# A change to a kernel

A Trainium2 kernel in raw Bass. Each change is traced through the code before it is run; then its result is given, and at the end why.

## The inputs

From the reference program:

~~~python
kernel_name = 'mk_seq_preln_d1_jaxref_r4_c3c013'
~~~

The reference program's inputs, by name, type and shape:

~~~text
L0_attn_x: float32 [4, 2048, 512]
L0_attn_time_maa_k: float32 [1, 1, 512]
L0_attn_time_maa_v: float32 [1, 1, 512]
L0_attn_time_maa_r: float32 [1, 1, 512]
L0_attn_time_maa_g: float32 [1, 1, 512]
L0_attn_time_decay: float32 [32, 1]
L0_attn_time_faaaa: float32 [32, 1]
L0_attn_Wr: float32 [512, 512]
L0_attn_Wk: float32 [512, 512]
L0_attn_Wv: float32 [512, 512]
L0_attn_Wg: float32 [512, 512]
L0_attn_Wo: float32 [512, 512]
L0_attn_gamma: float32 [512]
L0_attn_beta: float32 [512]
L0_ffn_W0: float32 [2048, 512]
L0_ffn_bias0: float32 [2048]
L0_ffn_W1: float32 [512, 2048]
L0_ffn_bias1: float32 [512]
~~~

## The kernel

This version passes the check below. Parts that the changes do not touch are left out, as marked.

~~~python
from contextlib import ExitStack
import numpy as np
import concourse.bass as bass
from concourse import mybir
F32, F16, I32, U16 = mybir.dt.float32, mybir.dt.float16, mybir.dt.int32, mybir.dt.uint16
ALU = mybir.AluOpType
ACT = mybir.ActivationFunctionType
AX = mybir.AxisListType
P = 128
C = 512
H, N = 32, 16
G = C // P
HID = 2048
Q = 64
BT, NT = 256, 2
# ... lines 16 to 31 left out
def rsqrt_step(eng, k, done, at, x, y, t):
# ... lines 33 to 36 left out
    elif k == 1:
        op = eng.tensor_scalar(y.bitcast(I32), t.bitcast(I32), -1.0, float(RSQRT_MAGIC), ALU.mult, ALU.add)
    elif k % 3 == 2:
        op = eng.tensor_tensor(t, y, y, ALU.mult)
    elif k % 3 == 0:
# ... lines 42 to 45 left out
PASSES = ((0, 0), (0, 1), (1, 0))
STACK_PER = 16 * 3
STEADY = 3
# ... lines 49 to 55 stand in the diff
SQRT_BIAS = 0x1FC00000
POW2_PER = 7
def piece(n, place):
    return PIECES * n + PREPARED_AT[n].index(place) if n < 2 and place in PREPARED_AT[n] else None
def rows(t):
    return slice(P * t, P * t + P)
def by_head(ap):
    return ap.rearrange("p (h d) -> p h d", h=H)
def program(nc, ctx, a, consts, x, out, wd, nb):
    def sb(name, shape, dt=F32, own=ctx):
        return own.enter_context(nc.sbuf_tensor(name, shape, dt))
    def ps(name, shape, dt=F32):
        return ctx.enter_context(nc.psum_tensor(name, shape, dt))
    def sem(name):
        return ctx.enter_context(nc.semaphore(name))
# ... lines 71 to 76 left out
    ident = sb("ident", [P, P])
    WT = sb("WT", [P, 5, 2, G, C], F16)
    rho = sb("rho", [P, 5])
# ... lines 80 to 109 left out
    mix = sb("mix", [P, 2, 2, G, BT], F16)
    B = ps("B", [P, C])
# ... lines 112 to 117 stand in the diff
    s_stash = [sem(f"s_stash{t}") for t in range(PIECES)]
    s_psq, s_pm, s_pall, s_pscl, s_ptr, s_phi, s_plo = (
        sem(f"s_{v}") for v in ("psq", "pm", "pall", "pscl", "ptr", "phi", "plo"))
    s_ones = sem("s_ones")
    s_xr = [sem(f"s_xr{t}") for t in range(2)]
    s_vbd = [sem(f"s_vbd{t}") for t in range(NT)]
    s_w = [sem(f"s_w{t}") for t in range(RING)]
    s_e0, s_n, s_x, s_t = (sem(f"s_{v}") for v in ("e0", "n", "x", "t"))
    s_bn, s_va, s_rs, s_mean, s_xn, s_X, s_xT, s_carry, s_dx, s_mix, s_mh, s_ml = (
        sem(f"s_{v}") for v in ("bn", "va", "rs", "mean", "xn", "X", "xT", "carry", "dx", "mix", "mh", "ml"))
    s_xw, s_xwT = sem("s_xw"), sem("s_xwT")
    s_yw, s_ywT = sem("s_yw"), sem("s_ywT")
    s_pK, s_pR, s_pG, s_pV, s_kh, s_kl, s_rh, s_rl = (
        sem(f"s_{v}") for v in ("pK", "pR", "pG", "pV", "kh", "kl", "rh", "rl"))
    s_vh, s_vl, s_vw, s_vwh, s_vwl, s_kN, s_tg, s_gT = (
        sem(f"s_{v}") for v in ("vh", "vl", "vw", "vwh", "vwl", "kN", "tg", "gT"))
    s_sc, s_am, s_ah, s_al, s_av, s_in, s_kv, s_km, s_S, s_wsf, s_Sh, s_Sl, s_yi, s_y = (
        sem(f"s_{v}") for v in ("sc", "am", "ah", "al", "av", "in", "kv", "km", "S", "wsf", "Sh", "Sl", "yi", "y"))
    s_ylo = sem("s_ylo")
    s_sq, s_gs, s_gn, s_yn, s_yT, s_af, s_yg, s_ygh, s_ygl, s_Wo, s_x1, s_zero = (
        sem(f"s_{v}") for v in ("sq", "gs", "gn", "yn", "yT", "af", "yg", "ygh", "ygl", "Wo", "x1", "zero"))
    s_fbn, s_xh, s_fx, s_up, s_h, s_dn, s_e, s_o = (
        sem(f"s_{v}") for v in ("fbn", "xh", "fx", "up", "h", "dn", "e", "o"))
# ... lines 141 to 153 left out
    def of_rows(first, last):
        return slice(int(first > ROWS), 1 + int(last == LATER))
# ... lines 156 to 161 left out
        at = of_rows(first, last)
# ... lines 163 to 166 left out
    def dve_power_half(eng, n, k):
# ... lines 168 to 172 left out
        at = slice(EDGES[first], EDGES[last + 1])
        rsqrt_step(eng, k, s_rs, powers(n), rs_a[:, at], rs_r[:, at], rs_t[:, at])
    def dve_last_powers(eng, kind):
# ... lines 176 to 179 left out
        at = slice(EDGES[kind], EDGES[kind + 1])
# ... lines 181 to 183 left out
        at = of_rows(*has(n))
        eng.wait_ge(s_rs, powers(n) + RSQRT_STEPS)
        eng.scalar_tensor_tensor(out=rs_n[:, at, :], in0=mv[:, at, :, 0], scalar=-1.0,
                                 in1=rs_r[:, :].rearrange("p (k c) -> p k c", k=2)[:, at, 0:NT],
                                 op0=ALU.mult, op1=ALU.mult).then_inc(s_mean, 1)
    def dve_dx(eng, n):
        eng.wait_ge(s_xT, NT * (n + 1))
        eng.wait_ge(s_carry, n + 1)
        eng.tensor_tensor(dx[:, :, :], xnT[:, :, 0:BT], xnT[:, :, 1:BT + 1], ALU.subtract).then_inc(s_dx, 1)
# ... lines 193 to 208 left out
    def act_xT(eng, n):
# ... lines 210 to 213 left out
        for t in range(NT):
            eng.wait_ge(s_X, NT * n + t + 1)
            src = T32 if t else B[:, :]
            eng.activation(xnT[:, :, 1 + P * t:1 + P * t + P], src.rearrange("p (g t) -> p g t", g=G),
                           ACT.Copy).then_inc(s_xT, 1)
# ... lines 219 to 230 left out
    def act_x_join(eng, n):
# ... lines 232 to 235 left out
        src = x_wordsT.rearrange("p (h t g k) -> p h g t k", h=2, t=NT, g=G)
        dst = halves(xnT[:, :, 1:BT + 1]).rearrange("p g (t k) h -> p h g t k", t=NT)
        for h in range(2):
            eng.activation(dst[:, h], src[:, h], ACT.Copy).then_inc(s_xT, 1)
    def act_mix_hi(eng, n, m):
# ... lines 241 to 243 left out
        elif due(2 * n):
            eng.wait_ge((s_pV, s_pG)[m], 2 * n)
        eng.activation(mix[:, m % 2, 0, :, :], mixf[:, m % 2, :, :], ACT.Copy).then_inc(s_mh, 1)
    def mix_lo(eng, n, m):
        eng.wait_ge(s_mh, 4 * n + m + 1)
        eng.tensor_tensor(mix[:, m % 2, 1, :, :], mixf[:, m % 2, :, :], mix[:, m % 2, 0, :, :],
                          ALU.subtract).then_inc(s_ml, 1)
    def pe_X(eng, n, t):
        eng.wait_ge(s_xn, NT * n + t + 1)
        dst = T32 if t else B
        for g in range(G):
            tr = eng.transpose(dst[:, rows(g)], xa[:, t, rows(g)], ident[:, :])
        tr.then_inc(s_X, 1)
# ... lines 257 to 274 left out
    def act_piece_square(eng, n, j, squares):
        q = PIECES * n + j
        eng.wait_ge(s_raw[j], 16 * (n + 1))
        if due(q):
            eng.wait_ge(s_psq, q)
        eng.activation(squares, raw_piece(j), ACT.Square, accum_out=f_sum[:, q:q + 1]).then_inc(s_psq, 1)
    def dve_power(eng, k, done, at, most, root, scale):
        if k > 0:
            eng.wait_ge(done, at + k)
        if k == 0:
            op = eng.tensor_scalar(root, most, 1e-24, None, ALU.max)
        elif k == 1:
            op = eng.tensor_scalar(root.bitcast(I32), root.bitcast(I32), 1, None, ALU.logical_shift_right)
        elif k == 2:
            op = eng.tensor_scalar(root.bitcast(I32), root.bitcast(I32), 1.0, float(SQRT_BIAS), ALU.mult, ALU.add)
        elif k == 3:
            op = eng.tensor_scalar(root.bitcast(I32), root.bitcast(I32), EXP_BITS, None, ALU.bitwise_and)
        elif k == 4:
            op = eng.reciprocal(scale, root)
        elif k == 5:
            op = eng.tensor_scalar(scale, scale, KS, None, ALU.mult)
# ... lines 296 to 308 stand in the diff
        mine = tabs[:, 3 * Q + 2:3 * Q + 10]
        ep = sb("ep", [P, NT * 8], F32, own)
        up = sb("up", [P, NT * 8], F32, own)
        un = sb("un", [P, H], F32, own)
        en = sb("en", [P, H], F32, own)
# ... lines 314 to 325 stand in the diff
            return 16 * G if u in (K_, R_) else 16
        def load(eng, u):
            if u in (K_, R_):
                source = weights[u].rearrange("(b q e) c -> b e q c", b=G, q=4)
                for b in range(G):
                    eng.dma_start(raw[:, u, b, :], source[b]).then_inc(landed[u], 16)
            else:
                eng.dma_start(raw[:, u, :, :], weights[u].rearrange("(b p) c -> p b c", p=P)).then_inc(landed[u], 16)
        def act_square(eng, u):
            eng.wait_ge(landed[u], full(u))
            if due(ORDER.index(u)):
# ... lines 337 to 356 stand in the diff
                eng.activation(WT[:, u, 0, 2 * half:2 * half + 2, :], tp[at % 3], ACT.Identity,
                               scale=scl[:, u:u + 1]).then_inc(s_hi, 1)
# ... lines 359 to 368 stand in the diff
                eng.activation(wmask[:, q, :], dist, ACT.Exp, scale=ep[:, q:q + 1]).then_inc(s_x, 1)
        def act_fades(eng):
# ... lines 371 to 374 left out
        def dve_ep(eng):
            eng.wait_ge(s_e0, 1)
            for p in range(2):
                half = slice(Q * p, Q * p + Q)
                eng.tensor_scalar(ep[half, :], en[half, p:H:2], -1.0, None, ALU.mult).then_inc(s_ep, 1)
        def dve_exponents(eng):
            eng.wait_ge(s_tab, 48)
            eng.tensor_scalar(wb[:, :], en[:, :], ages[:, 0:1], None, ALU.mult).then_inc(s_n, 1)
            eng.tensor_scalar(wk[:, :], en[:, :], ages[:, 1:2], None, ALU.mult).then_inc(s_n, 1)
            for p in range(2):
                half = slice(Q * p, Q * p + Q)
# ... lines 386 to 396 left out
        def dve_tables_rest(eng):
# ... lines 398 to 406 left out
            eng.memset(flag[:, :], 1.0).then_inc(s_t, 1)
            eng.wait_ge(s_t, 7)
# ... lines 409 to 414 stand in the diff
            eng.wait_ge(s_t, 10)
            eng.reciprocal(gn_eps[:, :], gn_eps[:, :]).then_inc(s_t, 1)
# ... lines 417 to 420 left out
            eng.tensor_scalar(half_rho_g[:, :], rho[:, G_:G_ + 1], 0.5 / KS, None, ALU.mult).then_inc(s_t, 1)
            eng.tensor_tensor(out_scale[:, :], rho[:, G_:G_ + 1], rho[:, O_:O_ + 1], ALU.mult).then_inc(s_t, 1)
# ... lines 423 to 425 left out
        with nc.Block() as block:
            @block.sync
            def _(eng):
                eng.dma_start(xa[:, :, :], x_rows(x, 0)).then_inc(s_xa, 16)
                eng.dma_start(ident[:, :], consts["ident"]).then_inc(s_ident, 16)
                load(eng, K_)
# ... lines 432 to 434 left out
                load(eng, R_)
                eng.dma_start(centring[:, :], consts["centring"]).then_inc(s_const, 16)
                for u in (V_, G_, O_):
# ... lines 438 to 443 left out
                              allow_slow_non_contiguous=True).then_inc(s_b, 16)
                eng.dma_start(b1[:, :], a["L0_ffn_bias1"].partition_broadcast(P)).then_inc(s_b, 16)
# ... lines 446 to 471 stand in the diff
                eng.dma_start(tabs[:, :], consts["tabs"]).then_inc(s_tab, 16)
                eng.dma_start(un[:, :], bonus.rearrange("h o -> (h o)").partition_broadcast(P)).then_inc(s_tab, 16)
# ... lines 474 to 478 left out
                eng.wait_ge(s_tab, 48)
                eng.activation(en[:, :], en[:, :], ACT.Exp).then_inc(s_e0, 1)
                act_exps(eng, 0)
                act_square(eng, K_)
                act_norm(eng, 0)
                act_exps(eng, 1)
                act_xT(eng, 0)
                act_hi(eng, K_)
# ... lines 487 to 507 stand in the diff
                    dve_stats(eng, 0, t)
                dve_ep(eng)
                for t in range(NT):
                    dve_mean_var(eng, 0, t)
                dve_row_var(eng, -1)
                for k in range(RSQRT_STEPS):
                    dve_power_half(eng, -1, k)
# ... lines 515 to 538 stand in the diff
    rT = sb("rT", [P, 2, G, BT], F16)
    kx = sb("kx", [P, 4, G, BT], F16)
    rx = sb("rx", [P, 4, G, BT], F16)
# ... lines 542 to 558 left out
    f_bn = sb("f_bn", [P, NT, 6])
    xh = sb("xh", [P, NT, C], F16)
# ... lines 561 to 567 stand in the diff
    y_wordsT = y[:, :, :].rearrange("p t c -> p (t c)").bitcast(U16)
    def gate_at(n, half):
# ... lines 570 to 576 left out
    def pe_piece_mean(eng, k):
        eng.wait_ge(s_ones, 1)
        eng.wait_ge(s_kl, 2 * k + 2)
        if k == 0:
            eng.wait_ge(s_psq, PIECES)
            sums = f_sum[:, 0:PIECES]
        else:
            eng.wait_ge(s_pm, 1)
            sums = f_most[:, :]
        eng.matmul(piece_mean[:, 0:1] if k else piece_mean, mean_of, sums, start=True, stop=True).then_inc(s_pall, 1)
    def dve_piece_most(eng):
        eng.wait_ge(s_psq, 2 * PIECES)
        eng.tensor_reduce(f_most[:, :], f_sum[:, PIECES:2 * PIECES], AX.X, ALU.max).then_inc(s_pm, 1)
    def dve_piece_scale(eng, k):
        eng.wait_ge(s_pall, k + 1)
        at = slice(PIECES, PIECES + 1) if k else slice(0, PIECES)
        most = piece_mean[:, 0:1] if k else piece_mean
        for i in range(POW2_PER):
            dve_power(eng, i, s_pscl, POW2_PER * k, most, f_rho[:, at], f_scl[:, at])
    def piece_scale(q):
        k = q // PIECES
        at = q if q < PIECES else PIECES
        return f_scl[:, at:at + 1], POW2_PER * k + POW2_PER - 1
    def pe_prepare(eng, n, place):
        q = piece(n, place)
        if q is None:
            return
        j = q % PIECES
# ... lines 605 to 610 stand in the diff
                    src = raw_piece(j)[:, C * i + P * b:C * i + P * b + P]
                else:
                    src = raw_piece(j)[:, 2 * P * b + P * i:2 * P * b + P * i + P]
                tr = eng.transpose(F[:, i, rows(b)], src, ident[:, :])
        tr.then_inc(s_ptr, 1)
    def act_prepare(eng, n, place):
# ... lines 617 to 623 left out
        eng.activation(parts_of(q % PIECES)[:, :, 0:C], F[:, :, :], ACT.Identity, scale=scale).then_inc(s_phi, 1)
    def dve_prepare(eng, n, place):
# ... lines 626 to 632 left out
        eng.scalar_tensor_tensor(out=parts[:, :, C:2 * C], in0=F[:, :, :], scalar=scale, in1=parts[:, :, 0:C],
                                 op0=ALU.mult, op1=ALU.subtract).then_inc(s_plo, 1)
# ... lines 635 to 638 left out
    def pe_project_T(eng, out, w, n, m, half):
        for gg in range(2):
            g = 2 * half + gg
            for i, (a, b) in enumerate(PASSES):
                for kk in range(G):
                    mm = eng.matmul(out[:, gg * BT:(gg + 1) * BT], WT[:, w, a, kk, rows(g)],
# ... lines 645 to 649 left out
    def pe_K(eng, n, half):
        if due(n):
            eng.wait_ge(s_am, 8 * (n - 1) + 7 + half)
        pe_project_T(eng, sc[:, half, :], K_, n, 0, half).then_inc(s_pK, 1)
    def pe_R(eng, n, half):
        if half == 0:
            if due(n - 1):
                eng.wait_ge(s_x1, NT * (n - 1))
            pe_project_T(eng, B, R_, n, 1, 0).then_inc(s_pR, 1)
        else:
            if due(NT * n):
                eng.wait_ge(s_y, NT * n)
            pe_project_T(eng, T32, R_, n, 1, 1).then_inc(s_pR, 1)
# ... lines 663 to 668 stand in the diff
                                start=(i == 0 and kk == 0), stop=(i == 2 and kk == G - 1))
        mm.then_inc(s_pV, 1)
    def pe_yT(eng, n):
# ... lines 672 to 676 left out
        if n == 1:
            eng.wait_ge(s_pscl, POW2_PER + 1)
        for t in range(NT):
            eng.wait_ge(s_yn, NT * p + t + 1)
            for g in range(G):
                tr = eng.transpose(sc[:, t, rows(g)], y[:, t, rows(g)], ident[:, :])
            tr.then_inc(s_yT, 1)
    def pe_scores(eng, n, c):
# ... lines 685 to 691 left out
        for x in range(2):
            if c:
                eng.wait_ge(s_am, 8 * n + 2 * (c - 1) + x + 1)
            for gg in range(2):
                g = 2 * x + gg
                for q in range(4):
                    for p in range(2):
                        head = slice(Q * p, Q * p + Q)
# ... lines 700 to 724 left out
    def pe_from_state(eng, n, t):
# ... lines 726 to 730 left out
        for g in range(G):
            for i, (a, b) in enumerate(PASSES):
                for cc in range(2):
                    at = P * t + Q * cc
                    mm = eng.matmul(Y[Q * cc:Q * cc + Q, 1, rows(g)], rT[:, a, g, at:at + Q],
                                    Shl[:, cc, b, rows(g)], start=(i == 0), stop=(i == 2))
                    if g == G - 1 and i == 2:
                        mm.then_inc(s_in, 1)
    def pe_kv(eng, n, t, ahead):
        if t == 0:
            if ahead:
                eng.wait_ge(s_xT, NT * (n + 2))
# ... lines 743 to 751 left out
        for g in range(G):
            for i, (a, b) in enumerate(PASSES):
                for cc in range(2):
                    part = slice(Q * cc, Q * cc + Q)
                    dst = Y[:, 1, rows(g)] if cc else T32[:, rows(g)]
                    mm = eng.matmul(dst, kN[part, a, g, t, :], vw[part, t, b, rows(g)],
# ... lines 758 to 760 left out
    def pe_G(eng, n, half, ahead):
        if half == 0:
            pe_mixed(eng, n, 3)
            eng.wait_ge(s_rl, 2 * n + 1)
            if ahead:
                eng.wait_ge(s_xT, NT * (n + 1) + 1)
        else:
            eng.wait_ge(s_gT, 2 * n + 1)
        pe_project_T(eng, B, G_, n, 3, half).then_inc(s_pG, 1)
    def pe_Wo(eng, n, t):
# ... lines 771 to 779 left out
        for i, (a, b) in enumerate(PASSES):
            for kk in range(G):
                mm = eng.matmul(B[:, :], yg[:, a, kk, rows(t)], WT[:, O_, b, kk, :],
                                start=(i == 0 and kk == 0), stop=(i == 2 and kk == G - 1))
        mm.then_inc(s_Wo, 1)
    def up_place(f, j):
        return Y[:, j % 2, :] if f >= nb - 2 else F[:, j % 2, :]
    def pe_up(eng, n, j):
        f = n - 2
        use = UNITS * f + j
        eng.wait_ge(s_w[use % RING], 16 * (use // RING + 1))
        if j == 0:
            eng.wait_ge(s_fx, 16 * (f + 1))
        if j >= 2:
            eng.wait_ge(s_h, NH * f + 2 * (j - 2) + 2)
        elif f == nb - 2:
            eng.wait_ge(s_y, NT * nb)
        elif f == nb - 1:
            eng.wait_ge(s_h, NH * f)
        elif due(f):
            eng.wait_ge(s_e, NT * (f - 1) + j + 1)
        else:
            eng.wait_ge(s_plo, 2 * PIECES)
        for i in range(2):
            for a in range(2):
                for kk in range(G):
                    mm = eng.matmul(up_place(f, j)[:, i * BT:(i + 1) * BT],
                                    ring[:, use % RING, i, a * C + kk * P:a * C + (kk + 1) * P], xT[:, :, kk, :],
                                    start=(kk == 0 and a == 0), stop=(kk == G - 1 and a == 1))
        mm.then_inc(s_up, 1)
    LAST_PARTS = ((0, 0, C, 2), (1, 0, C // 2, 1), (1, C // 2, C // 2, 1))
    def last_place(t, at, width):
        return sc[:, 0, 0:width] if at else F[:, t, at:at + width]
    def pe_last_down(eng):
        f = nb - 1
        eng.wait_ge(s_h, NH * nb)
        for t, at, width, count in LAST_PARTS:
            for j in range(4, 8):
# ... lines 818 to 820 left out
                for i in range(2):
                    k = 2 * j + i
                    for a in range(2):
                        mm = eng.matmul(last_place(t, at, width), hT[:, k, rows(t)],
# ... lines 825 to 827 left out
    def pe_down_of_last(eng, j):
# ... lines 829 to 832 left out
        for i in range(2):
            k = 2 * j + i
            for t, at, width, _ in LAST_PARTS:
# ... lines 836 to 839 left out
                for a in range(2):
                    mm = eng.matmul(last_place(t, at, width), hT[:, k, rows(t)],
# ... lines 842 to 844 left out
    def pe_down(eng, f, j):
# ... lines 846 to 852 left out
        for i in range(2):
            k = 2 * j + i
            for t in range(NT):
                if k == 0 and f == nb - 2:
                    eng.wait_ge(s_e, NT * (f - 1) + t + 1)
                elif k == 0:
                    eng.wait_ge(s_h, NH * (f + 1) - 2 * (NT - 1 - t))
                for a in range(2):
                    mm = eng.matmul(F[:, t, :], hT[:, k, rows(t)], ring[:, use % RING, i, a * C:(a + 1) * C],
                                    start=(k == 0 and a == 0), stop=(k == NH - 1 and a == 1))
        mm.then_inc(s_dn, 1)
    def pe_next_X(eng, n):
        eng.wait_ge(s_rl, 2 * n + 1)
        pe_X(eng, n + 1, 0)
        eng.wait_ge(s_rl, 2 * n + 2)
        pe_X(eng, n + 1, 1)
    def pe_after_attention(eng, n):
        for j in range(4, 8):
            pe_down(eng, n - 3, j)
# ... lines 872 to 880 stand in the diff
    def pe_step(eng, n):
        att_n, tail, ff, ahead, late = in_step(n)
# ... lines 883 to 891 left out
        if late:
# ... lines 893 to 895 left out
        if late:
# ... lines 897 to 900 left out
        if late:
            pe_down(eng, n - 3, 6)
        if att_n:
            pe_R(eng, n, 1)
            pe_prepare(eng, n, "R1")
# ... lines 906 to 917 stand in the diff
        if att_n:
            pe_V(eng, n, 1)
            pe_prepare(eng, n, "V1")
        if ff:
            pe_up(eng, n, 1)
        if tail and not y_by_dma(n - 1):
            pe_yT(eng, n)
        if ff:
            pe_up(eng, n, 2)
        if att_n:
            pe_prepare(eng, n, "X1")
        if ff:
            pe_up(eng, n, 3)
# ... lines 931 to 935 left out
        if ff:
            pe_up(eng, n, 4)
# ... lines 938 to 940 left out
        if ff:
            pe_up(eng, n, 5)
# ... lines 943 to 945 left out
        if ff:
            pe_up(eng, n, 6)
# ... lines 948 to 952 left out
        if ff:
            pe_up(eng, n, 7)
# ... lines 955 to 958 left out
        if ff:
# ... lines 960 to 963 left out
        if ff:
# ... lines 965 to 967 left out
        if ff:
# ... lines 969 to 972 left out
        if ff:
            pe_down(eng, n - 2, 3)
    def dve_lo(eng, projected, dst, half):
        g2 = slice(2 * half, 2 * half + 2)
        return eng.scalar_tensor_tensor(out=dst[:, 1, g2, :], in0=projected.rearrange("p (g t) -> p g t", g=2),
                                        scalar=1.0 / KS, in1=dst[:, 0, g2, :], op0=ALU.mult, op1=ALU.subtract)
    def dve_K_lo(eng, n, half):
        eng.wait_ge(s_kh, 2 * n + half + 1)
        dve_lo(eng, sc[:, half, :], kT, half).then_inc(s_kl, 1)
    def dve_R_lo(eng, n, half):
        eng.wait_ge(s_rh, 2 * n + half + 1)
        dve_lo(eng, T32 if half else B[:, :], rT, half).then_inc(s_rl, 1)
# ... lines 985 to 994 left out
        at = NT + H * t
        eng.tensor_tensor(by_head(y[:, t, :]), by_head(y[:, t, :]),
                          rs_r[:, at:at + H].unsqueeze(2).to_broadcast([P, H, N]), ALU.mult).then_inc(s_yn, 1)
    def dve_gated(eng, n):
        eng.wait_ge(s_af, G * (n + 1))
        for half in range(2):
            g2 = slice(2 * half, 2 * half + 2)
            eng.tensor_tensor(ygT[:, g2, :], ygT[:, g2, :], gT[:, gate_at(n, half), :, :], ALU.mult).then_inc(s_yg, 1)
    def dve_residual(eng, n, t):
        eng.wait_ge(s_xr[n % 2], 16 * (n // 2 + 1))
        eng.wait_ge(s_Wo, NT * n + t + 1)
        eng.scalar_tensor_tensor(out=x1[:, n % 2, t, :], in0=B[:, :], scalar=out_scale[:, 0:1],
# ... lines 1007 to 1031 left out
    def dve_weights_lo(eng, n, c):
        for x in range(2):
            eng.wait_ge(s_ah, 8 * n + 2 * c + x + 1)
            eng.tensor_tensor(att[:, c % 2, 1, C * x:C * x + C], att32[:, x, :], att[:, c % 2, 0, C * x:C * x + C],
                              ALU.subtract).then_inc(s_al, 1)
    def dve_state(eng, n, c):
        eng.wait_ge(s_kv, NCH * n + c + 1)
        dst = kv[:, :].rearrange("p (g c) -> p g c", g=G)
        src = (Y[:, 1, :] if c % 2 else T32).rearrange("p (g c) -> p g c", g=G)
        mask = headmask[:, :].unsqueeze(1).to_broadcast([P, G, P])
        if c < NCH - 1:
            eng.tensor_tensor(dst, src, mask, ALU.mult).then_inc(s_km, 1)
# ... lines 1044 to 1061 left out
        at = gate_at(n, half)
        eng.scalar_tensor_tensor(out=gT[:, at, :, :], in0=gT[:, at, :, :], scalar=1.0,
                                 in1=B[:, :].rearrange("p (g t) -> p g t", g=2),
                                 op0=ALU.add, op1=ALU.mult).then_inc(s_gT, 1)
    def dve_take_y(eng, n, t):
# ... lines 1067 to 1076 left out
        dst = y[:, t, :].rearrange("p (k q d) -> p k q d", k=2, q=8)
        sums = yi[:, :].rearrange("p (k q d) -> p k q d", k=2, q=8)
        eng.tensor_tensor(sums, halves[:, :, :, 1, :], sums, ALU.add).then_inc(s_ylo, 1)
        eng.wait_ge(s_ylo, NT * n + t + 1)
        eng.tensor_tensor(dst, halves[:, :, :, 0, :], sums, ALU.add).then_inc(s_y, 1)
# ... lines 1082 to 1098 left out
        for i, (t, at, width, count) in enumerate(LAST_PARTS):
# ... lines 1100 to 1133 left out
        for half in range(2):
# ... lines 1135 to 1190 left out
    def dve_step(eng, n):
        att_n, tail, ff, ahead, late = in_step(n)
# ... lines 1193 to 1204 left out
            for _ in range(min(count, len(mixes))):
                dve_mix(eng, n, *mixes.pop(0))
# ... lines 1207 to 1212 stand in the diff
            if tail:
                dve_variance(eng, n - 1, 1)
            if ahead:
# ... lines 1216 to 1221 stand in the diff
            mixing(1)
            if tail:
# ... lines 1224 to 1228 left out
            for k in range(RSQRT_STEPS):
                dve_power_half(eng, n, k)
                if att_n:
                    if k == 1 and not early:
                        dve_K_lo(eng, n, 0)
                    elif k == 6:
                        dve_K_lo(eng, n, 1)
                    elif k == 8 and not early:
# ... lines 1237 to 1243 left out
        if n > nb:
            dve_e(eng, n - 3)
# ... lines 1246 to 1257 stand in the diff
            dve_vw(eng, n, 0)
            if ahead:
# ... lines 1260 to 1265 stand in the diff
            dve_V_lo(eng, n, 1)
            dve_prepare(eng, n, "V1")
# ... lines 1268 to 1309 left out
    def act_project_hi(eng, projected, at, dst, half, src, made):
        eng.wait_ge(projected, at)
        eng.activation(dst[:, 0, 2 * half:2 * half + 2, :], src.rearrange("p (g t) -> p g t", g=2), ACT.Copy,
# ... lines 1313 to 1318 left out
    def act_R_hi(eng, n, half):
# ... lines 1320 to 1322 left out
        act_project_hi(eng, s_pR, 2 * n + half + 1, rT, half, T32 if half else B[:, :], s_rh)
    def act_V_hi(eng, n, t):
# ... lines 1325 to 1327 left out
        eng.activation(vN[:, t, 0, :, :].rearrange("p a (q d) -> p a q d", d=N),
                       Y[:, t, :].rearrange("p (q a d) -> p a q d", a=2, d=N), ACT.Copy, scale=1.0 / KS).then_inc(s_vh, 1)
# ... lines 1330 to 1334 left out
    def act_gated(eng, n):
# ... lines 1336 to 1338 left out
        for g in range(G):
            dst = ygT[:, g, :].rearrange("p (t i) -> p t i", t=NT)
            eng.activation(dst, dst if y_by_dma(n) else sc[:, :, rows(g)], ACT.Identity, bias=bet[:, g:g + 1],
# ... lines 1342 to 1348 left out
    def act_y_join(eng, n):
        eng.wait_ge(s_ywT, 16 * (n + 2 - STEADY))
        src = y_wordsT.rearrange("p (h t g k) -> p h g t k", h=2, t=NT, g=G)
        dst = halves(ygT[:, :, :]).rearrange("p g (t k) h -> p h g t k", t=NT)
        for h in range(2):
            eng.activation(dst[:, h], src[:, h], ACT.Copy).then_inc(s_yT, 1)
    def act_gated_hi(eng, n):
# ... lines 1356 to 1358 left out
        for t in range(NT):
            eng.activation(yg[:, 0, :, rows(t)], ygT[:, :, rows(t)], ACT.Copy).then_inc(s_ygh, 1)
# ... lines 1361 to 1378 left out
    def act_square(eng, n, t):
        eng.wait_ge(s_y, NT * n + t + 1)
        eng.activation(ysq[:, :], y[:, t, :], ACT.Square).then_inc(s_sq, 1)
# ... lines 1382 to 1385 left out
        at = EDGES[LATER]
# ... lines 1387 to 1403 left out
    def act_steady(eng, n, ahead):
# ... lines 1405 to 1443 left out
        act_square(eng, n, 0)
# ... lines 1445 to 1447 left out
        if ahead:
            act_square(eng, n, 1)
    def act_after_attention(eng, n):
        act_fnorm(eng, n - 2)
        act_square(eng, n - 1, 1)
# ... lines 1453 to 1460 left out
    def act_step(eng, n):
        att_n, tail, ff, ahead, late = in_step(n)
# ... lines 1463 to 1465 left out
        if n == nb:
            act_after_attention(eng, n)
# ... lines 1468 to 1481 stand in the diff
            act_mix_hi(eng, n, 2)
            act_K_hi(eng, n, 1)
        if ff:
# ... lines 1485 to 1496 stand in the diff
            act_prepare(eng, n, "R1")
            act_V_hi(eng, n, 0)
# ... lines 1499 to 1501 left out
        if ff:
# ... lines 1503 to 1507 left out
        if ff:
# ... lines 1509 to 1511 left out
        if ff:
            act_gelu(eng, n, 2)
        if ff and not att_n:
# ... lines 1515 to 1518 left out
        if ff and att_n:
# ... lines 1520 to 1526 left out
        if ff:
# ... lines 1528 to 1533 left out
        if ff:
# ... lines 1535 to 1540 left out
        if ff:
# ... lines 1542 to 1544 left out
        if ff:
            act_gelu(eng, n, 7)
        if att_n:
            act_weights_hi(eng, n, 2)
            act_prepare(eng, n, "sc2")
            act_square(eng, n, 0)
            if n == 0:
                act_piece_square(eng, 1, 0, squares)
                act_piece_square(eng, 1, 1, squares)
            act_state_hi(eng, n, 2)
            if n == 0:
                act_piece_square(eng, 1, 2, squares)
            act_weights_hi(eng, n, 3)
            act_prepare(eng, n, "sc3")
            if n == 0:
                act_piece_square(eng, 1, 3, squares)
            act_state_hi(eng, n, 3)
            if n == 0:
                act_piece_square(eng, 1, 4, squares)
            act_square(eng, n, 1)
    def pool_gated_lo(eng, n):
        for t in range(NT):
            eng.wait_ge(s_ygh, NT * n + t + 1)
            eng.tensor_tensor(yg[:, 1, :, rows(t)], ygT[:, :, rows(t)], yg[:, 0, :, rows(t)],
                              ALU.subtract).then_inc(s_ygl, 1)
    def pool_state_lo(eng, n, c):
        eng.wait_ge(s_Sh, NCH * n + c + 1)
        b = (c + 1) % 2
        eng.tensor_tensor(Shl[:, b, 1, :], S[:, :], Shl[:, b, 0, :], ALU.subtract).then_inc(s_Sl, 1)
# ... lines 1574 to 1577 left out
    def pool_step(eng, n):
        att_n, tail, ff, ahead, late = in_step(n)
        if late and n < nb + 2:
            pool_o(eng, n - 3)
        if att_n:
            for t in range(NT):
                eng.wait_ge(s_vwh, NT * n + t + 1)
                eng.tensor_tensor(vw[:, t, 1, :], vw32[:, :], vw[:, t, 0, :], ALU.subtract).then_inc(s_vwl, 1)
# ... lines 1586 to 1604 left out
    def sp_stack(eng, dst, src, which, landed):
        for i in range(3):
            eng.dma_start(dst[i:P:4, :, :, :], src[:, PASSES[i][which], :, :]).then_inc(landed, 16)
# ... lines 1608 to 1618 left out
    def sp_fx(eng, f):
        eng.wait_ge(s_xh, NT * (f + 1))
        if due(f):
            eng.wait_ge(s_up, 8 * f)
        eng.dma_start_transpose(xT[:, :, :, :].rearrange("p t g c -> p (t g) c"),
                                xh[:, :, :].rearrange("p t c -> p (t c)")).then_inc(s_fx, 16)
# ... lines 1625 to 1637 left out
    def sp_steady(eng, n, ahead):
# ... lines 1639 to 1642 left out
        sp_fx(eng, n - 2)
# ... lines 1644 to 1666 left out
    def sp_step(eng, n):
        att_n, tail, ff, ahead, late = in_step(n)
# ... lines 1669 to 1672 left out
        if n > nb and ff:
            sp_fx(eng, n - 2)
# ... lines 1675 to 1682 stand in the diff
            sp_k_tokens(eng, n)
        if late:
# ... lines 1685 to 1689 left out
        if late:
# ... lines 1691 to 1695 left out
        if late and n < nb + 2:
# ... lines 1697 to 1703 left out
        if ff:
# ... lines 1705 to 1709 left out
        if ff:
# ... lines 1711 to 1718 left out
        if ff:
# ... lines 1720 to 1742 left out
        if ff:
# ... lines 1744 to 1815 left out
~~~

## The check

Each version is built for the chip and then run in the instruction-level simulator with its race detector on. The run must end, and the outputs must be finite and agree with the reference within bounds. A version can fail by a data race, a semaphore race, a deadlock, NaN or inf, wrong values, a read of memory that it has not written, or a refusal by the build. The simulator fills memory that was never written with NaN and refuses most reads of bytes that still belong to an earlier tile.

## Change 1, to the kernel above

~~~diff
--- before.py
+++ after.py
@@ -49,7 +49,6 @@
 BY_DMA = STEADY + 1
 K_, R_, V_, G_, O_ = range(5)
 ORDER = (K_, R_, V_, G_, O_)
-TOGETHER = ((K_,), (R_,), (V_, G_, O_))
 PIECES = 8
 PREPARED_AT = (("R1", "V0", "V1", "G0", "sc1", "G1", "sc2", "sc3"),
                ("V0", "V1", "X1", "G0", "sc1", "G1", "sc2", "sc3"))
@@ -112,6 +111,7 @@
     YT = ps("YT", [P, 3, C])
     Y = YT[:, 0:2, :]
     T32 = YT[:, 2, :]
+    F = ps("F", [P, 2, C])
     s_ident, s_const, s_maa, s_tin, s_b = (sem(f"s_{v}") for v in ("ident", "const", "maa", "tin", "b"))
     s_xa, s_st, s_kx, s_rx = (sem(f"s_{v}") for v in ("xa", "st", "kx", "rx"))
     s_raw = [sem(f"s_raw{t}") for t in range(PIECES)]
@@ -296,13 +296,21 @@
         else:
             op = eng.tensor_scalar(root, root, 1.0 / KS, None, ALU.mult)
         op.then_inc(done, 1)
+    scl = sb("scl", [P, 5])
+    s_wlo = sem("s_wlo")
+    def dve_weight_lo(eng, u, half, src):
+        at = 2 * ORDER.index(u) + half
+        eng.wait_ge(s_wlo, at)
+        two = slice(2 * half, 2 * half + 2)
+        eng.scalar_tensor_tensor(out=WT[:, u, 1, two, :], in0=src, scalar=scl[:, u:u + 1],
+                                 in1=WT[:, u, 0, two, :], op0=ALU.mult, op1=ALU.subtract).then_inc(s_wlo, 1)
     def prepare():
         own = ctx.enter_context(ExitStack())
         raw = sb("raw", [P, 5, G, C], F32, own)
         centring = sb("centring", [P, P], F32, own)
         junk = sb("junk", [P, G * C], F32, own)
         sums = sb("sums", [P, 5], F32, own)
-        scl = sb("scl", [P, 5], F32, own)
+        means = sb("means", [P, P], F32, own)
         tabs = sb("tabs", [P, 3 * Q + 2 + 8], F32, own)
         dist, after, same = (tabs[:, Q * k:Q * k + Q] for k in range(3))
         ages = tabs[:, 3 * Q:3 * Q + 2]
@@ -314,12 +322,11 @@
         en_mine = sb("en_mine", [P, G, 8], F32, own)
         ec = sb("ec", [P, G], F32, own)
         diag = sb("diag", [P, NT * 8, Q], F32, own)
-        tp4 = own.enter_context(nc.psum_tensor("tp4", [P, 2, 2, C], F32))
-        tp = (tp4[:, 0, :, :], tp4[:, 1, :, :], Y)
+        tp = (F[:, :, :], own.enter_context(nc.psum_tensor("tp1", [P, 2, C], F32))[:, :, :], Y)
         landed = [own.enter_context(nc.semaphore(f"landed{u}")) for u in range(5)]
-        s_tab, s_sum, s_all, s_tr, s_hi, s_lo = (
-            own.enter_context(nc.semaphore(f"s_{v}")) for v in ("tab", "sum", "all", "tr", "hi", "lo"))
-        s_scl = [own.enter_context(nc.semaphore(f"s_scl{u}")) for u in range(len(TOGETHER))]
+        s_tab, s_means, s_sum, s_all, s_tr, s_hi = (
+            own.enter_context(nc.semaphore(f"s_{v}")) for v in ("tab", "means", "sum", "all", "tr", "hi"))
+        s_scl = [own.enter_context(nc.semaphore(f"s_scl{u}")) for u in ORDER]
         s_ep = own.enter_context(nc.semaphore("s_ep"))
         nq = NT * 8
         def full(u):
@@ -337,20 +344,21 @@
                 eng.wait_ge(s_sum, ORDER.index(u))
             eng.activation(junk[:, :], raw[:, u, :, :].rearrange("p b c -> p (b c)"), ACT.Square,
                            accum_out=sums[:, u:u + 1]).then_inc(s_sum, 1)
-        def columns(together):
-            return slice(together[0], together[-1] + 1)
-        def pool_most(eng, k):
-            at = columns(TOGETHER[k])
-            eng.wait_ge(s_sum, ORDER.index(TOGETHER[k][-1]) + 1)
-            eng.partition_all_reduce(sums[:, at], sums[:, at], P, bass.bass_isa.ReduceOp.max).then_inc(s_all, 1)
-        def dve_scale(eng, k):
-            at = columns(TOGETHER[k])
-            eng.wait_ge(s_all, k + 1)
+        def pe_mean(eng, u):
+            eng.wait_ge(s_means, 1)
+            eng.wait_ge(s_sum, ORDER.index(u) + 1)
+            if u == R_:
+                eng.wait_ge(s_xT, 1)
+            if u != K_:
+                eng.wait_ge(s_scl[ORDER[ORDER.index(u) - 1]], 1)
+            eng.matmul(B[:, u:u + 1], means[:, :], sums[:, u:u + 1], start=True, stop=True).then_inc(s_all, 1)
+        def dve_scale(eng, u):
+            at = slice(u, u + 1)
+            eng.wait_ge(s_all, ORDER.index(u) + 1)
             for i in range(POW2_PER - 1):
-                dve_power(eng, i, s_scl[k], 0, sums[:, at], rho[:, at], scl[:, at])
-            eng.wait_ge(s_scl[k], POW2_PER - 1)
+                dve_power(eng, i, s_scl[u], 0, B[:, at], rho[:, at], scl[:, at])
         def act_hi(eng, u):
-            eng.wait_ge(s_scl[min(u, len(TOGETHER) - 1)], POW2_PER - 1)
+            eng.wait_ge(s_scl[u], POW2_PER - 1)
             for half in range(2):
                 at = 2 * ORDER.index(u) + half
                 eng.wait_ge(s_tr, at + 1)
@@ -359,10 +367,8 @@
         def dve_lo(eng, u):
             for half in range(2):
                 at = 2 * ORDER.index(u) + half
-                two = slice(2 * half, 2 * half + 2)
                 eng.wait_ge(s_hi, at + 1)
-                eng.scalar_tensor_tensor(out=WT[:, u, 1, two, :], in0=tp[at % 3], scalar=scl[:, u:u + 1],
-                                         in1=WT[:, u, 0, two, :], op0=ALU.mult, op1=ALU.subtract).then_inc(s_lo, 1)
+                dve_weight_lo(eng, u, half, tp[at % 3])
         def act_exps(eng, half):
             eng.wait_ge(s_ep, 2)
             for q in range(nq // 2 * half, nq // 2 * (half + 1)):
@@ -409,6 +415,8 @@
             eng.memset(flag[:, 0:nb + 1:T // BT], 0.0).then_inc(s_t, 1)
         def dve_factors(eng):
             eng.wait_ge(s_t, 8)
+            for u in ORDER:
+                eng.wait_ge(s_scl[u], POW2_PER - 1)
             eng.tensor_tensor(gn_eps[:, :], rho[:, K_:K_ + 1], rho[:, R_:R_ + 1], ALU.mult).then_inc(s_t, 1)
             eng.wait_ge(s_t, 9)
             eng.tensor_tensor(gn_eps[:, :], gn_eps[:, :], rho[:, V_:V_ + 1], ALU.mult).then_inc(s_t, 1)
@@ -446,26 +454,41 @@
             @block.tensor
             def _(eng):
                 eng.wait_ge(s_ident, 16)
-                for u in ORDER:
-                    eng.wait_ge(landed[u], full(u))
-                    if u == V_:
-                        eng.wait_ge(s_const, 16)
-                    for half in range(2):
-                        at = 2 * ORDER.index(u) + half
-                        if at >= 3:
-                            eng.wait_ge(s_lo, at - 2)
-                        for i in range(2):
-                            for b in range(G):
-                                dst = tp[at % 3][:, i, rows(b)]
-                                src = raw[:, u, b, rows(2 * half + i)]
-                                if u == V_:
-                                    tr = eng.matmul(dst, src, centring[:, :], start=True, stop=True)
-                                else:
-                                    tr = eng.transpose(dst, src, ident[:, :])
-                        tr.then_inc(s_tr, 1)
-                    if u == K_:
-                        for t in range(NT):
-                            pe_X(eng, 0, t)
+                def transposes(u, half):
+                    if half == 0:
+                        eng.wait_ge(landed[u], full(u))
+                        if u == V_:
+                            eng.wait_ge(s_const, 16)
+                    at = 2 * ORDER.index(u) + half
+                    if at >= 3:
+                        eng.wait_ge(s_wlo, at - 2)
+                    for i in range(2):
+                        for b in range(G):
+                            dst = tp[at % 3][:, i, rows(b)]
+                            src = raw[:, u, b, rows(2 * half + i)]
+                            if u == V_:
+                                tr = eng.matmul(dst, src, centring[:, :], start=True, stop=True)
+                            else:
+                                tr = eng.transpose(dst, src, ident[:, :])
+                    tr.then_inc(s_tr, 1)
+                transposes(K_, 0)
+                transposes(K_, 1)
+                pe_mean(eng, K_)
+                eng.wait_ge(s_scl[K_], 1)
+                for t in range(NT):
+                    pe_X(eng, 0, t)
+                transposes(R_, 0)
+                pe_mean(eng, R_)
+                transposes(R_, 1)
+                transposes(V_, 0)
+                pe_mean(eng, V_)
+                transposes(V_, 1)
+                pe_mean(eng, G_)
+                transposes(G_, 0)
+                transposes(G_, 1)
+                transposes(O_, 0)
+                pe_mean(eng, O_)
+                transposes(O_, 1)
             @block.scalar
             def _(eng):
                 eng.dma_start(en[:, :], decay.rearrange("h o -> (h o)").partition_broadcast(P)).then_inc(s_tab, 16)
@@ -487,21 +510,18 @@
                 act_square(eng, R_)
                 act_mix_hi(eng, 0, 0)
                 act_fades(eng)
+                act_square(eng, V_)
                 act_hi(eng, R_)
-                act_square(eng, V_)
                 act_square(eng, G_)
+                act_hi(eng, V_)
                 act_square(eng, O_)
                 act_mix_hi(eng, 0, 1)
-                act_hi(eng, V_)
-                for j in range(2):
-                    act_piece_square(eng, 0, j, junk[:, 0:2 * C])
                 act_hi(eng, G_)
                 act_hi(eng, O_)
-                act_piece_square(eng, 0, 2, junk[:, 0:2 * C])
+                act_piece_square(eng, 0, 0, junk[:, 0:2 * C])
             @block.gpsimd
             def _(eng):
-                for k in range(len(TOGETHER)):
-                    pool_most(eng, k)
+                eng.memset(means[:, :], 1.0 / P).then_inc(s_means, 1)
             @block.vector
             def _(eng):
                 for t in range(NT):
@@ -515,24 +535,26 @@
                 dve_row_mean(eng, -1)
                 eng.memset(xnT[:, :, 0:1], 0.0).then_inc(s_carry, 1)
                 dve_exponents(eng)
-                dve_scale(eng, 0)
+                dve_scale(eng, K_)
                 dve_tables(eng)
                 eng.wait_ge(s_maa, 64)
                 dve_dx(eng, 0)
                 for g in range(G):
                     dve_mix(eng, 0, 0, g)
                 dve_lo(eng, K_)
-                dve_scale(eng, 1)
+                dve_scale(eng, R_)
                 for g in range(G):
                     dve_mix(eng, 0, 1, g)
                 mix_lo(eng, 0, 0)
                 dve_lo(eng, R_)
+                dve_scale(eng, V_)
+                dve_lo(eng, V_)
+                dve_scale(eng, G_)
                 dve_tables_rest(eng)
-                dve_scale(eng, 2)
+                dve_scale(eng, O_)
                 mix_lo(eng, 0, 1)
                 dve_factors(eng)
-                for u in (V_, G_, O_):
-                    dve_lo(eng, u)
+                dve_lo(eng, G_)
         own.close()
     prepare()
     kT = sb("kT", [P, 2, G, BT], F16)
@@ -561,7 +583,6 @@
     xT = sb("xT", [P, NT, G, P], F16)
     e16 = sb("e16", [P, NT, C], F16)
     sc = ps("sc", [P, 2, C])
-    F = ps("F", [P, 2, C])
     x_words = att32[:, :, :].rearrange("p a c -> p (a c)").bitcast(U16)
     x_wordsT = att[:, 0, :, :].rearrange("p a c -> p (a c)").bitcast(U16)
     y_words = ygT[:, :, :].rearrange("p g t -> p (g t)").bitcast(U16)
@@ -605,6 +626,8 @@
         eng.wait_ge(s_raw[j], 16 * (n + 1))
         if due(q):
             eng.wait_ge(s_plo, q)
+        else:
+            eng.wait_ge(s_wlo, 10)
         for i in range(2):
             for b in range(G):
                 if n == 0:
@@ -663,6 +686,8 @@
     def pe_V(eng, n, t):
         if due(NT * n):
             eng.wait_ge(s_yi if t else s_y, NT * n)
+        elif t == 0:
+            eng.wait_ge(s_wlo, 9)
         for i, (a, b) in enumerate(PASSES):
             for kk in range(G):
                 mm = eng.matmul(Y[:, t, :], mix[:, 0, a, kk, rows(t)], WT[:, V_, b, kk, :],
@@ -872,9 +897,10 @@
         for j in range(2):
             pe_up(eng, n, j)
         pe_yT(eng, n)
-        for j in range(2, 8):
+        for j in range(2, 7):
             pe_up(eng, n, j)
         pe_Wo(eng, n, 0)
+        pe_up(eng, n, 7)
         pe_Wo(eng, n, 1)
         for j in range(4):
             pe_down(eng, n - 2, j)
@@ -906,12 +932,14 @@
         if late:
             pe_down(eng, n - 3, 7)
         if att_n:
-            if n < 2:
-                pe_piece_mean(eng, n)
+            if n == 0:
+                pe_piece_mean(eng, 0)
             pe_mixed(eng, n, 2)
             pe_V(eng, n, 0)
             if n < STEADY:
                 pe_next_X(eng, n)
+            if n == 1:
+                pe_piece_mean(eng, 1)
             pe_prepare(eng, n, "V0")
         if ff:
             pe_up(eng, n, 0)
@@ -1207,6 +1235,8 @@
         if n <= nb + 1:
             if early:
                 mixing(G)
+            if n == 0:
+                dve_weight_lo(eng, O_, 0, Y)
             if ahead:
                 dve_stats(eng, n + 1, 0)
             mixing(1)
@@ -1216,6 +1246,8 @@
                 dve_stats(eng, n + 1, 1)
             if att_n and early:
                 dve_K_lo(eng, n, 0)
+            if n == 0:
+                dve_weight_lo(eng, O_, 1, F[:, :, :])
             if ahead:
                 for t in range(NT):
                     dve_mean_var(eng, n + 1, t)
@@ -1246,12 +1278,10 @@
         if att_n:
             if n == 0:
                 dve_piece_scale(eng, 0)
-            if n == 1:
-                dve_piece_most(eng)
             dve_R_lo(eng, n, 0)
             dve_R_lo(eng, n, 1)
             if n == 1:
-                dve_piece_scale(eng, 1)
+                dve_piece_most(eng)
             dve_prepare(eng, n, "R1")
             if late:
                 dve_e(eng, n - 3)
@@ -1260,6 +1290,8 @@
                 dve_carry(eng, n + 1)
             eng.tensor_scalar(wsf[:, :], ws[:, :], flag[:, n + 1:n + 2], None, ALU.mult).then_inc(s_wsf, 1)
             dve_V_lo(eng, n, 0)
+            if n == 1:
+                dve_piece_scale(eng, 1)
             dve_prepare(eng, n, "V0")
             mix_lo(eng, n, 3)
             dve_vw(eng, n, 1)
@@ -1468,14 +1500,14 @@
             return
         squares = xh[:, :, :].rearrange("p t c -> p (t c)")
         if n == 0:
-            for j in range(3, 6):
+            for j in range(1, 3):
                 act_piece_square(eng, 0, j, squares)
         if n == 1:
             act_piece_square(eng, 1, 5, squares)
         if att_n:
             act_K_hi(eng, n, 0)
         if n == 0:
-            act_piece_square(eng, 0, 6, squares)
+            act_piece_square(eng, 0, 3, squares)
         if n == 1:
             act_piece_square(eng, 1, 6, squares)
         if att_n:
@@ -1485,12 +1517,17 @@
             act_fnorm(eng, n - 2)
         if att_n:
             if n == 0:
-                act_piece_square(eng, 0, 7, squares)
+                act_piece_square(eng, 0, 4, squares)
+                act_piece_square(eng, 0, 5, squares)
             if n == 1:
                 act_piece_square(eng, 1, 7, squares)
             act_R_hi(eng, n, 0)
             act_mix_hi(eng, n, 3)
+            if n == 0:
+                act_piece_square(eng, 0, 6, squares)
             act_R_hi(eng, n, 1)
+            if n == 0:
+                act_piece_square(eng, 0, 7, squares)
         if ahead:
             act_norm(eng, n + 1)
         if att_n:
@@ -1675,8 +1712,11 @@
         if late:
             sp_weights(eng, use)
             sp_weights(eng, use + 1)
+        if n == nb:
+            sp_fx(eng, n - 2)
+        if late:
             sp_weights(eng, use + 2)
-        if n <= nb and ff:
+        if n < nb and ff:
             sp_fx(eng, n - 2)
         if att_n:
             sp_kx(eng, n)
~~~

### Trace

1. Hunks, in the diff's order.
- `TOGETHER` removed.
- PSUM `F` [P,2,C] allocated before `prepare`.
- `scl`, `s_wlo`, `dve_weight_lo` made global.
- `means` [P,P] replaces the local `scl`.
- `tp` becomes (`F`, `tp1`, `Y`); `s_means` added, `s_lo` dropped, five `s_scl`.
- `pool_most` replaced by `pe_mean` into `B[:, u]`; `dve_scale` per weight, trailing wait removed.
- `dve_lo` calls `dve_weight_lo`.
- `dve_factors` waits on all `s_scl`.
- PE, ScalarE, GpSimd and DVE orders of `prepare` rewritten; O's low halves leave `prepare`.
- `pe_prepare` gains `s_wlo` >= 10, `pe_V` gains `s_wlo` >= 9.
- `pe_up(n, 7)`, `pe_piece_mean(1)`, `dve_piece_most`, `dve_piece_scale(1)`, piece squares and `sp_fx` move.
- `dve_weight_lo(O_, 0, Y)` and `(O_, 1, F)` added in step 0.

2. PSUM space. In `prepare`: `B` 1 bank, `YT` 3, `F` 2, `tp1` 2, total 8 banks, 16384 bytes per partition. Afterwards `tp1` is freed and `sc` takes 2: again 8. It fits exactly.

3. Legality. `B[:, u:u+1]` is a one-column fp32 matmul output; `pe_piece_mean` already writes `piece_mean[:, 0:1]` in the same form. `dve_power` k = 0 reads PSUM on DVE and writes `rho` in SBUF. `dve_weight_lo` has one PSUM tensor input. GpSimd touches only `means` in SBUF, and `pe_mean` waits `s_means` >= 1.

4. Bank `B` in `prepare`. Is any column overwritten while it is read?
- `pe_mean(K_)` writes column 0; `dve_scale` waits `s_all` >= 1; `pe_X(0, 0)` follows `wait_ge(s_scl[K_], 1)`, the only read of `B`.
- `pe_mean(R_)` waits `s_xT` >= 1, the copy of `B` for t = 0.
- V, G, O each wait `s_scl[previous]` >= 1.
- Only k = 0 of `dve_power` reads `most`, so count 1 frees the bank each time.

5. Rotation of `tp`. at = 0..9 gives F, tp1, Y, F, tp1, Y, F, tp1, Y, F. O half 0 (at 8) lies in `Y` and half 1 (at 9) in `F`, matching the step 0 calls. `transposes` at 3 waits `s_wlo` >= 1 (reader of at 0); at 9 waits >= 7 (reader of at 6). `dve_lo` follows `s_hi`, so the ScalarE read is covered too. `tp1` is last read at 7, inside `prepare`.

6. Deadlock inside `prepare`.
- PE at 2 needs only the landing. `pe_mean(R_)` needs `s_sum` 2; `act_square(R_)` follows `act_hi(K_)`, which needs `s_scl[K_]` 6 and `s_tr` 2, both earlier.
- at 3, 4 need `dve_lo(K_)`, which precedes `dve_scale(R_)`. `act_hi(R_)` needs `s_tr` 4.
- `pe_mean(V_)` needs `s_sum` 3, issued before `act_hi(R_)`. at 5 needs `s_wlo` 3 from `dve_lo(R_)`.
- `pe_mean(G_)` needs `s_sum` 4 and `s_scl[V_]` 1. at 6, 7 need `s_wlo` 4, 5; `dve_lo(V_)` precedes `dve_scale(G_)`.
- at 8 needs 6. `pe_mean(O_)` needs `s_sum` 5 and `s_scl[G_]` 1. at 9 needs 7, from `dve_lo(G_)`, the last DVE call.
- `dve_lo(G_)` needs `s_hi` 7, 8. `act_hi(G_)` follows `act_mix_hi(0, 1)`, whose mixes DVE issued early, and `act_mix_hi(0, 0)` is long past.
- `act_hi(O_)` needs `s_tr` 10, reached after `s_wlo` 7. No cycle forms.

7. Waits removed. The trailing `wait_ge(s_scl[k], 6)` guarded DVE reads of `scl` and `rho`. `dve_lo` waits `s_hi`, which `act_hi` raises only after `s_scl[u]` >= 6. `dve_factors` now waits all five. `dve_weight_lo(O_)` has no `s_hi` wait and relies on the end of the `prepare` block; `kT`, `rT` and `sc` reuse freed bytes after `own.close()`, which rests on that same join. The Trainium skill does not say how a block ends.

8. `s_wlo` counts. `dve_weight_lo` waits `at` and raises to `at + 1`, strictly in turn: 8 at the end of `prepare`, 9 and 10 in step 0. One engine increments it, so each wait has one meaning.

9. Step 0, `Y`. `pe_V(0, 0)` waits 9, the DVE read of both banks; `pe_V(0, 1)` follows on PE. `pe_R(0, 1)` writes `T32`, the third bank, which is disjoint. `due` is left out; with argument 0 the new branch needs it false, and the use `due(ORDER.index(u))` in `act_square` fits that.

10. Step 0, `F`. `pe_prepare` at q = 0 ("R1") waits 10. Before its second call DVE passes `dve_K_lo(0, 0)`, which needs `s_kh` 1 and `pe_K`, earlier on PE than R1. `WT[:, O_, 1]` is read by `pe_Wo(0)` in step 1, after that wait on PE. One open point: `piece_mean` is defined in lines left out, so whether it overlaps `Y` or `F` is not shown. `pe_piece_mean(0)` follows the wait for 10 on PE, so either case is closed.

11. Piece squares in step 0. Order 0 | 1, 2, 3, 4, 5, 6, 7 keeps `s_psq` sequential. Piece 7 now follows `act_R_hi(0, 1)`, which needs `s_pR` 2. `pe_piece_mean(0)` waits `s_psq` 8 after `pe_R(0, 1)` and `pe_prepare(0, "R1")`; the latter needs only `s_raw` and `s_wlo` as printed. DVE runs `dve_piece_scale(0)` before `dve_R_lo(0, 0)`. Does a ScalarE step before piece 7 wait on DVE beyond that point? `act_mix_hi(0, 3)` waits on a mix in lines left out; previously piece 7 preceded it. The wait `(s_pV, s_pG)[m]` indexes only m < 2. `mix[:, 1]` for m = 3 is reused after R's projection; `mixf[:, 1]` needs DVE mix 3, issued through `mixing` calls whose position is not printed. `mix_lo(n, 3)` lies later and `mixing(G)`, `mixing(1)` lie earlier; a cycle is possible but not shown.

12. `pe_piece_mean(1)` moved after `pe_V(1, 0)` and `pe_next_X(1)`. `pe_yT` waits `s_pscl` 8 at n = 1, which points to `piece_mean` in `sc`; neither `pe_V` nor `pe_X` writes `sc`. `s_pm` comes from `dve_piece_most` after `dve_R_lo(1, 1)`. `dve_piece_scale(1)` follows `dve_V_lo(1, 0)` and `dve_carry(2)`, which depend on PE work issued before the mean, and precedes `dve_prepare(1, "V0")`. "R1" is absent from `PREPARED_AT[1]`, so no earlier user of that scale exists.

13. Tail. `pe_up(nb, 7)` after `pe_Wo(nb, 0)`: it writes `Y[:, 1]` under `s_h`, `pe_Wo` writes `B`. `pe_Wo(nb, 1)` now follows `pe_up` 7, which needs gelu 5, already needed in order. `sp_fx(nb - 2)` moves ahead of the third `sp_weights`; its waits `s_xh` and `s_up` >= 8f concern earlier work, and the early `sp_fx` call for n > nb is untouched.

14. Values. The mean of row sums replaces their maximum, so the power-of-two scale grows by a small factor for weights with similar rows. `rho` and `scl` come from the same root and cancel. `KS` is left out, so the fp16 margin cannot be formed.

15. Forecast. No fault follows from the printed lines. The riskiest new access is the deferred DVE read of `F` in step 0 against the first piece transposes, closed by `eng.wait_ge(s_wlo, 10)`. The possible cycle of step 11 and the block join of step 7 remain unshown. A pass is expected.

Verdict before the run: it passes the check (chance of passing: 66 in 100).

### Result

The version passed the check. It also gave the right result on a Trainium2 chip.

## Why change 1 passed

A near version read memory that it had not written, or went out of bounds:

~~~text
RuntimeError: Attempt to read data for psum tensor F (id: 5) accessed memory that's potentially conflicting with
  - tp4 (line 324, 
~~~

From that version to this one:

~~~diff
--- before.py
+++ after.py
@@ -112,4 +112,5 @@
     Y = YT[:, 0:2, :]
     T32 = YT[:, 2, :]
+    F = ps("F", [P, 2, C])
     s_ident, s_const, s_maa, s_tin, s_b = (sem(f"s_{v}") for v in ("ident", "const", "maa", "tin", "b"))
     s_xa, s_st, s_kx, s_rx = (sem(f"s_{v}") for v in ("xa", "st", "kx", "rx"))
@@ -322,6 +323,5 @@
         ec = sb("ec", [P, G], F32, own)
         diag = sb("diag", [P, NT * 8, Q], F32, own)
-        tp4 = own.enter_context(nc.psum_tensor("tp4", [P, 2, 2, C], F32))
-        tp = (tp4[:, 1, :, :], tp4[:, 0, :, :], Y)
+        tp = (F[:, :, :], own.enter_context(nc.psum_tensor("tp1", [P, 2, C], F32))[:, :, :], Y)
         landed = [own.enter_context(nc.semaphore(f"landed{u}")) for u in range(5)]
         s_tab, s_means, s_sum, s_all, s_tr, s_hi = (
@@ -584,5 +584,4 @@
     e16 = sb("e16", [P, NT, C], F16)
     sc = ps("sc", [P, 2, C])
-    F = ps("F", [P, 2, C])
     x_words = att32[:, :, :].rearrange("p a c -> p (a c)").bitcast(U16)
     x_wordsT = att[:, 0, :, :].rearrange("p a c -> p (a c)").bitcast(U16)
~~~

The exposed place is the pair of calls deferred out of `prepare`: `dve_weight_lo(eng, O_, 0, Y)` and `dve_weight_lo(eng, O_, 1, F[:, :, :])` in step 0. With `at = 2 * ORDER.index(u) + half` and `tp[at % 3]`, O gives at 8, slot 2, and at 9, slot 0. Both must outlive `own.close()` under the name that is read later.

The line `tp = (F[:, :, :], ... "tp1" ..., Y)`, with `F` allocated before `prepare`, does that: at 9 is written as `F` and read as `F`. Of the three slots only `tp1` is freed, and its last use is at 7, read by `dve_lo(eng, G_)` inside `prepare`. `wait_ge(s_wlo, 9)` in `pe_V` and `wait_ge(s_wlo, 10)` in `pe_prepare` hold PE off both places until the reads finish.

In the near version slot 0 was `tp4[:, 1, :, :]`, and `F` was allocated after `tp4` was freed. The transposes of at 9 wrote under `tp4`, and a read under `F` met bytes still belonging to it: "psum tensor F ... potentially conflicting with tp4". The message does not name the instruction; it is likely the deferred read of `F`. The rule comes from the check and the message: most reads of bytes that still belong to an earlier tile are refused. The near version on a chip: not run.

The trace in hindsight. Step 5 decided it: at 8 in `Y`, at 9 in `F`, `tp1` last read at 7. Steps 8 to 10 closed the overwrites.

Step 6 is brief but true where it calls `act_mix_hi(0, 0)` long past: on ScalarE `act_mix_hi(eng, 0, 0)` precedes `act_hi(eng, R_)`, so the wait on it in `mix_lo(eng, 0, 0)`, which precedes `dve_lo(eng, R_)` on DVE, closes no cycle.

Step 7 (block join) rested on what the skill does not say; steps 9 (`due`), 11 (mix position), 12 (`piece_mean` placed in `sc` by inference), 13 and 14 (`KS`) rested on left-out lines. The pass settles for this run the cycle of step 11, the join of step 7 and the fp16 margin of step 14.

To carry over. When a read of a rotating PSUM buffer is deferred past the scope that frees its scratch tensors, compute the slot index of the last writes and check that they were made under the same, still allocated tensor that the later read names. Then check that the next writer of those banks waits on the deferred read's semaphore count.
